# A change to a kernel

A Trainium2 kernel in Tile for eight cores. Each change is traced through the code before it is run; then its result is given, and at the end why.

## The inputs

From the reference program:

~~~python
kernel_name = 'mk_decoder_postln_d1_seqx_r4_565eb8'
~~~

The reference program's inputs, by name, type and shape, before any split over the cores:

~~~text
x: bfloat16 [8, 512, 256]
ctx_1024: bfloat16 [8, 512, 256]
L0_attn_Wq: bfloat16 [256, 256]
L0_attn_bq: bfloat16 [256]
L0_attn_Wk: bfloat16 [256, 64]
L0_attn_bk: bfloat16 [64]
L0_attn_Wv: bfloat16 [256, 64]
L0_attn_bv: bfloat16 [64]
L0_attn_Wo: bfloat16 [256, 256]
L0_attn_bo: bfloat16 [256]
L0_xattn_W_Q: bfloat16 [16, 256, 64]
L0_xattn_W_K: bfloat16 [16, 256, 64]
L0_xattn_W_V: bfloat16 [16, 256, 64]
L0_xattn_W_O: bfloat16 [16, 64, 256]
L0_xattn_b_Q: bfloat16 [16, 64]
L0_xattn_b_K: bfloat16 [16, 64]
L0_xattn_b_V: bfloat16 [16, 64]
L0_xattn_b_O: bfloat16 [256]
L0_ffn_gate_w: bfloat16 [256, 64]
L0_ffn_shared_gate_w: bfloat16 [256, 1]
L0_ffn_shared_gate_up_w: bfloat16 [256, 1024]
L0_ffn_shared_down_w: bfloat16 [512, 256]
L0_ffn_expert_gate_up_w: bfloat16 [64, 256, 256]
L0_ffn_expert_down_w: bfloat16 [64, 128, 256]
~~~

## The kernel

This version passes the check below. Parts that the changes do not touch are left out, as marked.

~~~python
import numpy as np
import concourse.bass as bass
from concourse import mybir
from concourse.libnrt import PhysicalAddress
from concourse.replica_groups import get_dma_mask_from_physical, logical_to_physical_core_id
BF = mybir.dt.bfloat16
F32 = mybir.dt.float32
I32 = mybir.dt.int32
AF = mybir.ActivationFunctionType
ALU = mybir.AluOpType
AX = mybir.AxisListType.X
GROUPS = [list(range(8))]
MAGIC = 12582912.0
_ALL = ("core_a", "core_b", "hbm")
DUMP = None
def input_shard_spec():
    return {
        "x": (_ALL, None, None),
        "ctx_1024": (_ALL, None, None),
        "L0_ffn_expert_gate_up_w": (_ALL, None, None),
        "L0_ffn_expert_down_w": (_ALL, None, None),
    }
def to_first(logical, rank):
    me = logical_to_physical_core_id(logical, 0)
    there = logical_to_physical_core_id(logical - logical % 8 + rank, 0)
    return there, get_dma_mask_from_physical(me, there)
def _constants():
    p = np.arange(128)
    ident = np.eye(128, dtype=np.float32)
    negge = -(p[:, None] >= p[None, :]).astype(np.float32)
    ones = np.ones((128, 128), np.float32)
    neg4k = -4096 * ident
    reset = np.ones((128, 8, 32), np.float32)
    reset[:, :, 0] = 0
    iolo = np.broadcast_to(np.arange(16)[:, None], (16, 8)).reshape(1, 128)
    iohi = np.broadcast_to(np.arange(8)[:, None], (8, 8)).reshape(1, 64)
    dmask = (p[:, None] % 8 == np.arange(8)[None, :]).astype(np.float32)
    lomask = (p[:, None] // 8 == np.arange(16)[None, :]).astype(np.float32)
    e128 = np.broadcast_to((2048 - 128 * np.arange(8))[:, None], (8, 32)).reshape(1, 256)
    own = 128 * np.arange(8)[None, :] + p[:, None] + 128
    pcol = p[:, None].astype(np.float32)
    parts = dict(ident=ident, neg4k=neg4k, negge=negge, ones=ones, dmask=dmask, lomask=lomask,
                 iolo=np.broadcast_to(iolo, (128, 128)), iohi=np.broadcast_to(iohi, (128, 64)))
    parts32 = dict(reset=reset.reshape(128, 256), e128=np.broadcast_to(e128, (128, 256)), own=own, pcol=pcol,
                   ident=ident)
    return parts, parts32
def kernel(tc, ins, outs):
# ... lines 48 to 50 left out
    V, S, G, T, SY = nc.vector, nc.scalar, nc.gpsimd, nc.tensor, nc.sync
    out = outs[0]
    I = lambda n: ins[n]
    with ExitStack() as es:
        cp = es.enter_context(tc.tile_pool(name="const", bufs=1))
        wk = es.enter_context(tc.tile_pool(name="work", bufs=2))
        att = ExitStack()
        apool = att.enter_context(tc.tile_pool(name="attn", bufs=1))
        cur = {"p": apool}
        keep = {"wS", "sgl", "x2r", "x2b", "x2T", "gw", "sgu", "sdn", "egu", "edn", "zeros", "nhalf", "k16", "k32", "io", "eps"}
        pp = att.enter_context(tc.tile_pool(name="probs", bufs=6))
        ps = es.enter_context(tc.tile_pool(name="ps_s", bufs=2, space=bass.MemoryType.PSUM))
        pa = es.enter_context(tc.tile_pool(name="ps_a", bufs=2, space=bass.MemoryType.PSUM))
        pm = es.enter_context(tc.tile_pool(name="ps_m", bufs=2, space=bass.MemoryType.PSUM))
        dr = es.enter_context(tc.tile_pool(name="dram", bufs=1, space=bass.MemoryType.DRAM))
        def ct(name, shape, dt=BF):
            return (cp if name in keep else cur["p"]).tile(shape, dt, name=name)
        def load(name, shape, src, dt=BF, eng=None):
            t = ct(name, shape, dt)
            (eng or SY).dma_start(out=t[:], in_=src)
            return t
        def dump(name, ap):
            if DUMP is not None:
                DUMP(nc, name, ap)
# ... lines 75 to 82 left out
        k16 = ct("k16", [128, n16])
        k32 = ct("k32", [128, n32], F32)
# ... lines 85 to 94 left out
        K16, o = {}, 0
# ... lines 96 to 98 left out
        K32, o = {}, 0
# ... lines 100 to 105 left out
        G.dma_start(out=br[0:4, :].rearrange("g (h c) -> g h c", c=32)[:, :, 0:16],
                    in_=I("L0_attn_bq")[:].rearrange("(h g d) -> g h d", h=4, g=4))
        G.dma_start(out=br[4:5, :].rearrange("g (h c) -> g h c", c=32)[:, :, 0:16],
                    in_=I("L0_attn_bk")[:].rearrange("(g h d) -> g h d", g=1, h=4))
# ... lines 110 to 118 left out
        KT = ct("KT", [128, 16, 512])
# ... lines 120 to 123 left out
        WK = ct("WK", [128, 2, 16, 64])
# ... lines 125 to 127 left out
        WV = ct("WV", [128, 2, 16, 64])
# ... lines 129 to 131 left out
        WQ = ct("WQ", [128, 2, 16, 64])
# ... lines 133 to 136 left out
        WO = load("WO", [128, 8, 256], I("L0_xattn_W_O")[:, :, :].rearrange("(a b) e d -> (b e) a d", b=2))
        bO = load("bO", [128, 256], I("L0_xattn_b_O")[:].partition_broadcast(128), eng=G)
        gw = ct("gw", [128, 2, 65])
# ... lines 140 to 142 left out
        sgu = load("sgu", [128, 2, 1024], I("L0_ffn_shared_gate_up_w")[:, :].rearrange("(a p) n -> p a n", p=128))
        sdn = load("sdn", [128, 4, 256], I("L0_ffn_shared_down_w")[:, :].rearrange("(a p) n -> p a n", p=128))
        SY.dma_start(out=k32[:], in_=d32[:, :])
        SY.dma_start(out=k16[:, 128:], in_=d16[:, 128:])
        egu = load("egu", [128, 8, 2, 256], I("L0_ffn_expert_gate_up_w")[:, :, :].rearrange("e (a p) n -> p e a n", p=128))
        edn = load("edn", [128, 8, 256], I("L0_ffn_expert_down_w")[:, :, :].rearrange("e p n -> p e n"))
        ydram = dr.tile([4096, 256], BF, name="ydram")
        xtab = dr.tile([4096, 256], BF, name="xtab")
        zeros = ct("zeros", [128, 2048])
# ... lines 152 to 154 left out
        eps = ct("eps", [128, 1], F32)
        V.memset(eps[:], 1e-5)
        nhalf = ct("nhalf", [128, 4], F32)
        V.memset(nhalf[:], -0.5)
        def ln_stats(src, name):
            st = wk.tile([128, 6], F32, name=name + "_st")
            V.bn_stats(out=st[:], in_=src)
            mv = wk.tile([128, 2], F32, name=name + "_mv")
            V.bn_aggr(out=mv[:], in_=st[:])
            ve = wk.tile([128, 1], F32, name=name + "_ve")
            V.tensor_scalar(out=ve[:], in0=mv[:, 1:2], scalar1=1e-5, scalar2=None, op0=ALU.add)
            rs = wk.tile([128, 1], F32, name=name + "_rs")
            G.tensor_tensor(out=rs[:], in0=ve[:], in1=nhalf[:, 0:1], op=ALU.pow)
            return mv, rs
        def ln_apply(dst, src, mv, rs):
            V.tensor_scalar(out=dst, in0=src, scalar1=mv[:, 0:1], scalar2=rs[:], op0=ALU.subtract, op1=ALU.mult)
        def layernorm(src, dsts, name):
            mv, rs = ln_stats(src, name)
            for d in dsts:
                ln_apply(d, src, mv, rs)
# ... lines 175 to 184 left out
        VA = ct("VA", [128, 4, 16, 65])
        V.memset(VA[:, :, :, 64:65], 1.0)
        QT = ct("QT", [128, 8, 512])
        Z2 = ct("Z2", [128, 4, 16, 64])
        x2r = ct("x2r", [128, 4, 256], F32)
        x2b = ct("x2b", [128, 4, 256])
        x2T = ct("x2T", [128, 2, 512])
        rl = ct("rl", [128, 2, 4, 16, 1], F32)
        def transpose_in(src, dst, a, pool, act=False):
            t = pool.tile([128, 512], BF, name="m")
            for i in range(4):
                T.transpose(t[:, i * 128:(i + 1) * 128], src[:, i, a * 128:(a + 1) * 128], ident)
            if act:
                S.activation(out=dst[:, a, :], in_=t[:], func=AF.Copy)
            else:
                V.tensor_copy(out=dst[:, a, :], in_=t[:])
        def bias2():
            t = pm.tile([128, 32], BF, name="m")
            T.transpose(t[:], br2[:], ident[0:32, 0:32])
            V.tensor_copy(out=bcol2[:], in_=t[:])
        def q1proj(g, hf, pool, act=False):
            t = pool.tile([128, 256], F32, name="m")
            for a in range(2):
                T.matmul(t[:], wqp[:, a, g, :, :], xT[:, a, hf * 256:(hf + 1) * 256], start=a == 0, stop=a == 1)
            o = qT[:, g, hf * 256:(hf + 1) * 256]
            if act:
                S.activation(out=o, in_=t[:], func=AF.Identity, bias=bcols[:, g:g + 1])
            else:
                V.tensor_scalar(out=o, in0=t[:], scalar1=bcols[:, g:g + 1], scalar2=None, op0=ALU.add)
        def v1proj():
            t = pm.tile([128, 4, 64], F32, name="m")
            for kb in range(4):
                for a in range(2):
                    T.matmul(t[:, kb, :], xT[:, a, kb * 128:(kb + 1) * 128], wv[:, a, :], start=a == 0, stop=a == 1)
            V.tensor_tensor(out=va[:, :, :, 0:16], in0=t[:].rearrange("p k (h d) -> p k h d", h=4),
                            in1=bv[:].rearrange("p (o h d) -> p o h d", o=1, h=4).to_broadcast([128, 4, 4, 16]), op=ALU.add)
        open_ = {}
        def kproj(hp, a, pool):
            if a == 0:
                open_["k", hp] = pool.tile([128, 512], F32, name="m")
            t = open_["k", hp]
            T.matmul(t[:], WK[:, a, 2 * hp:2 * hp + 2, :], cT[:, a, :], start=a == 0, stop=a == 1)
            if a == 1:
                kt = wk.tile([128, 512], BF, name="kt")
                V.tensor_scalar(out=kt[:], in0=t[:], scalar1=bcol2[:, 8 + hp:9 + hp], scalar2=None, op0=ALU.add)
                for h2 in range(2):
                    r = slice(64 * h2, 64 * h2 + 64)
                    G.tensor_copy(out=KT[r, 2 * hp + h2, :], in_=kt[r, :])
        def vproj(kb, hf, a, pool):
            if a == 0:
                open_["v", kb, hf] = pool.tile([128, 512], F32, name="m")
            t = open_["v", kb, hf]
            T.matmul(t[:], cT[:, a, kb * 128:(kb + 1) * 128], WV[:, a, 8 * hf:8 * hf + 8, :], start=a == 0, stop=a == 1)
            if a == 1:
                V.tensor_tensor(out=VA[:, kb, 8 * hf:8 * hf + 8, 0:64], in0=t[:].rearrange("p (h e) -> p h e", e=64),
                                in1=bV[:, hf * 512:(hf + 1) * 512].rearrange("p (h e) -> p h e", e=64), op=ALU.add)
        def qproj(q0, n, part, half, pool):
            m = 512 // n
            if half == 0:
                open_["q", q0, part] = pool.tile([128, m, n], F32, name="m")
            t = open_["q", q0, part]
            for j in range(half * m // 2, (half + 1) * m // 2):
                hp = part * m + j
                for a in range(2):
                    T.matmul(t[:, j, :], WQ[:, a, 2 * hp:2 * hp + 2, :], x1T[:, a, q0:q0 + n], start=a == 0, stop=a == 1)
            if half == 1:
                V.tensor_tensor(out=QT[:, part * m:part * m + m, q0:q0 + n], in0=t[:],
                                in1=bcol2[:, part * m:part * m + m].rearrange("p (j o) -> p j o", o=1).to_broadcast([128, m, n]), op=ALU.add)
        acc1 = {}
        class Step1:
            lag = 0
            def __init__(self, tiles, g, h0):
                self.tiles, self.g, self.h0 = tiles, g, h0
                self.nq, self.nh = 128 * len(tiles), 2 // len(tiles)
            def scores(self):
                q0 = self.tiles[0] * 128
                st = ps.tile([128, self.nh, 4, self.nq], F32, name="s")
                for h in range(self.nh):
                    for kb in range(4):
                        T.matmul(st[:, h, kb, :], kTp[:, self.h0 + h, kb * 128:(kb + 1) * 128], qT[:, self.g, q0:q0 + self.nq], start=True, stop=True)
                self.p = pp.tile([128, self.nh, 4, self.nq], BF, name="p")
                S.activation(out=self.p[:], in_=st[:], func=AF.Exp, scale=0.25, bias=shift[:])
            def values(self):
                if self.g == 0 and self.h0 == 0:
                    for i in self.tiles:
                        acc1[i] = pa.tile([128, 272], F32, name="acc")
                for h in range(self.nh):
                    c = (self.g * 4 + self.h0 + h) * 17
                    for n_, i in enumerate(self.tiles):
                        for kb in range(4):
                            T.matmul(acc1[i][:, c:c + 17], self.p[:, h, kb, n_ * 128:(n_ + 1) * 128], va[:, kb, self.h0 + h, :],
                                     start=kb == 0, stop=kb == 3)
        class Step2:
            lag = 1
            def __init__(self, tiles, hp):
                self.tiles, self.hp = tiles, hp
                self.base = tiles[0] * 128
                self.pieces, o = [], 0
                for kb in range(tiles[-1] + 1):
                    q0 = max(0, kb * 128 - self.base)
                    self.pieces.append((kb, q0, 128 * len(tiles) - q0, o))
                    o += 128 * len(tiles) - q0
                self.o = o
            def scores(self):
                st = ps.tile([128, 2, 512], F32, name="s")
                self.p = p = pp.tile([128, 2, 512], BF, name="p")
# ... lines 291 to 301 left out
            def values(self):
                nt = len(self.tiles)
                per = 2 // nt
                if self.hp % per == 0:
                    acc1["c"] = pa.tile([128, nt, 2 * per, 65], F32, name="acc")
# ... lines 307 to 321 left out
        def sl(i):
            return slice(i * 128, (i + 1) * 128) if isinstance(i, int) else bass.ds(i * 128, 128)
        def kk(i):
            return i if isinstance(i, int) else "loop"
        def row(t, i):
            return t[:, i, :] if isinstance(i, int) else t[:, bass.ds(i, 1), :].rearrange("p o h -> p (o h)")
        def post1a(i):
            a3 = acc1[i][:].rearrange("p (h c) -> p h c", c=17)
            V.reciprocal(out=rl[:, 0, i], in_=a3[:, :, 16:17])
            z = wk.tile([128, 16, 16], BF, name="z1")
            V.tensor_tensor(out=z[:], in0=a3[:, :, 0:16], in1=rl[:, 0, i].to_broadcast([128, 16, 16]), op=ALU.mult)
            post1t(z, i)
        def post1t(z, i):
            zf = z[:].rearrange("p h d -> p (h d)")
            t = pm.tile([128, 2, 128], BF, name="m")
            for a in range(2):
                T.transpose(t[:, a, :], zf[:, a * 128:(a + 1) * 128], ident)
            tmp["zT", kk(i)] = wk.tile([128, 2, 128], BF, name="zT1")
            V.tensor_copy(out=tmp["zT", kk(i)][:], in_=t[:])
        def post1b(i):
            o_ = pm.tile([128, 256], F32, name="m")
            for a in range(2):
                T.matmul(o_[:], tmp["zT", kk(i)][:, a, :], wo[:, a, :], start=a == 0, stop=a == 1)
            pre = wk.tile([128, 256], F32, name="pre")
            V.tensor_tensor(out=pre[:], in0=o_[:], in1=row(xb, i), op=ALU.add)
            tmp["x", kk(i)] = wk.tile([128, 256], BF, name="x1b")
            layernorm(pre[:], [tmp["x", kk(i)][:], row(x1r, i)], "ln1")
            G.tensor_tensor(out=row(x1r, i), in0=row(x1r, i), in1=bO[:], op=ALU.add)
        def post1c(i):
            t = pm.tile([128, 2, 128], BF, name="m")
            for a in range(2):
                T.transpose(t[:, a, :], tmp["x", kk(i)][:, a * 128:(a + 1) * 128], ident)
            V.tensor_copy(out=x1T[:, :, sl(i)], in_=t[:])
        def post2a(i):
            post2t(Z2[:, i, :, :].rearrange("p h e -> p (h e)"), i)
        def post2t(zf, i):
            t = pm.tile([128, 8, 128], BF, name="m")
            for a in range(8):
                T.transpose(t[:, a, :], zf[:, a * 128:(a + 1) * 128], ident)
            tmp["zT", kk(i)] = wk.tile([128, 8, 128], BF, name="zT2")
            V.tensor_copy(out=tmp["zT", kk(i)][:], in_=t[:])
        def post2b(i):
            o_ = pm.tile([128, 256], F32, name="m")
            for a in range(8):
                T.matmul(o_[:], tmp["zT", kk(i)][:, a, :], WO[:, a, :], start=a == 0, stop=a == 7)
            pre = wk.tile([128, 256], F32, name="pre")
            V.tensor_tensor(out=pre[:], in0=o_[:], in1=row(x1r, i), op=ALU.add)
            tmp["pre", kk(i)] = pre[:], *ln_stats(pre[:], "ln1")
        def post2n(i):
            ln_apply(row(x2b, i), *tmp["pre", kk(i)])
        def post2r(i):
            ln_apply(row(x2r, i), *tmp["pre", kk(i)])
        z3T = ct("z3T", [128, 8, 128])
        def post2c(i, act=False):
            t = pm.tile([128, 2, 128], BF, name="m")
            for a in range(2):
                T.transpose(t[:, a, :], row(x2b, i)[:, a * 128:(a + 1) * 128], ident)
            if act:
                S.activation(out=x2T[:, :, sl(i)], in_=t[:], func=AF.Copy)
            else:
                V.tensor_copy(out=x2T[:, :, sl(i)], in_=t[:])
        wS = ct("wS", [128, 8, 4, 8])
        sgl = ct("sgl", [128, 4, 1], F32)
        def gate_l(i):
            lg = tmp["lg", kk(i)] = pm.tile([128, 65], F32, name="m")
            for a in range(2):
                T.matmul(lg[:], x2T[:, a, sl(i)], gw[:, a, :], start=a == 0, stop=a == 1)
        def gate_x(i):
            lg = tmp["lg", kk(i)]
            m8 = wk.tile([128, 8], F32, name="m8")
            V.max(out=m8[:], in_=lg[:, 0:64])
            nm = wk.tile([128, 1], F32, name="nm")
            V.tensor_scalar(out=nm[:], in0=m8[:, 0:1], scalar1=-1.0, scalar2=None, op0=ALU.mult)
            ex = wk.tile([128, 64], F32, name="ex")
            S.activation(out=ex[:], in_=lg[:, 0:64], func=AF.Exp, bias=nm[:])
            mk = wk.tile([128, 64], F32, name="mk")
            V.tensor_scalar(out=mk[:], in0=lg[:, 0:64], scalar1=m8[:, 7:8], scalar2=1.0, op0=ALU.is_ge, op1=ALU.subtract)
            S.activation(out=row(sgl, i), in_=lg[:, 64:65], func=AF.Copy)
            tmp["g", kk(i)] = ex, mk
        def gate_n(i):
            ex, mk = tmp["g", kk(i)]
            sm = wk.tile([128, 1], F32, name="sm")
            V.scalar_tensor_tensor(out=ex[:], in0=mk[:], scalar=1.0, in1=ex[:], op0=ALU.add, op1=ALU.mult, accum_out=sm[:])
            V.reciprocal(out=sm[:], in_=sm[:])
            w = wS[:, :, i, :] if isinstance(i, int) else wS[:, :, bass.ds(i, 1), :].rearrange("p s o e -> p (s o) e")
            V.scalar_tensor_tensor(out=w, in0=ex[:].rearrange("p (s e) -> p s e", s=8), scalar=sm[:],
                                   in1=mk[:].rearrange("p (s e) -> p s e", s=8), op0=ALU.mult, op1=ALU.add)
        def gate_a(i):
            gate_l(i)
            gate_x(i)
            gate_n(i)
        flag = ct("flag", [1, 1], I32)
        ok = ct("ok", [128, 128])
        def in_range(c0, c1):
            r = rl[:].rearrange("p a i h o -> p (a i h o)")[:, c0:c1]
            V.tensor_scalar(out=ok[:, c0:c1], in0=r, scalar1=1e-30, scalar2=None, op0=ALU.is_ge)
            V.scalar_tensor_tensor(out=ok[:, c0:c1], in0=r, scalar=1e25, in1=ok[:, c0:c1], op0=ALU.is_le, op1=ALU.mult)
        def count():
            cnt = wk.tile([128, 1], BF, name="cnt")
            with nc.allow_low_precision("whole numbers up to 128"):
                V.tensor_reduce(out=cnt[:], in_=ok[:], axis=AX, op=ALU.add)
            return cnt
        def check(cnt):
            t = pm.tile([1, 1], F32, name="m")
            T.matmul(t[:], cnt[:], K16["ones"][:, 0:1], start=True, stop=True)
            V.tensor_scalar(out=flag[:], in0=t[:], scalar1=16383.5, scalar2=None, op0=ALU.is_lt)
        def head_max(src, scale):
            mx = apool.tile([128, 1], F32, name="mx")
            V.tensor_reduce(out=mx[:], in_=src, axis=AX, op=ALU.max)
            V.tensor_scalar(out=mx[:], in0=mx[:], scalar1=-scale, scalar2=None, op0=ALU.mult)
            p = apool.tile([128, 512], BF, name="pf")
            S.activation(out=p[:], in_=src, func=AF.Exp, scale=scale, bias=mx[:])
            t = pm.tile([128, 4, 128], BF, name="m")
            for kb in range(4):
                T.transpose(t[:, kb, :], p[:, kb * 128:(kb + 1) * 128], ident)
            pT = apool.tile([128, 4, 128], BF, name="pT")
            V.tensor_copy(out=pT[:], in_=t[:])
            return pT
        def with_row_max(o3):
            zz = apool.tile([128, 16, 16], BF, name="zz")
            with tc.For_i(0, 4) as i:
                with tc.For_i(0, 16) as hd:
                    acc = pm.tile([128, 17], F32, name="m")
                    st = pa.tile([128, 512], F32, name="acc")
# ... lines 446 to 449 left out
                    r = apool.tile([128, 1], F32, name="rf")
# ... lines 451 to 455 left out
            with tc.For_i(0, 8) as hp:
                t = pm.tile([128, 512], F32, name="m")
# ... lines 458 to 460 left out
            ki = apool.tile([128, 512], I32, name="ki")
            G.iota(ki[:], pattern=[[1, 512]], base=0, channel_multiplier=0)
            kf = apool.tile([128, 512], F32, name="kf")
            V.tensor_copy(out=kf[:], in_=ki[:])
            qi = apool.tile([128, 4], I32, name="qi")
            G.iota(qi[:], pattern=[[128, 4]], base=0, channel_multiplier=1)
            qf = apool.tile([128, 4], F32, name="qf")
            V.tensor_copy(out=qf[:], in_=qi[:])
            z2 = apool.tile([128, 16, 64], BF, name="z2")
            with tc.For_i(0, 4) as i:
                hide = apool.tile([128, 512], F32, name="hide")
                V.tensor_scalar(out=hide[:], in0=kf[:], scalar1=qf[:, bass.ds(i, 1)], scalar2=-3e38, op0=ALU.is_gt, op1=ALU.mult)
                with tc.For_i(0, 16) as hd:
                    acc = pm.tile([128, 65], F32, name="m")
                    st = pa.tile([128, 512], F32, name="acc")
                    T.matmul(st[:], QT[:].rearrange("p a q -> p (a q)")[:, bass.ds((hd & 14) * 256 + i * 128, 128)], row(KT, hd), start=True, stop=True)
                    sm_ = apool.tile([128, 512], F32, name="scf")
# ... lines 478 to 481 left out
                    r = apool.tile([128, 1], F32, name="rf2")
# ... lines 483 to 487 left out
                pre = wk.tile([128, 256], F32, name="pre")
# ... lines 489 to 493 left out
        def at(n, f, *a):
            fill.setdefault(n, []).append((f, a))
# ... lines 496 to 503 left out
        def halves(n, f, *a):
            at(n, f, *a, 0, pm)
            at(n + 1, f, *a, 1, pm)
# ... lines 507 to 545 left out
        if True:
# ... lines 547 to 549 left out
            t = pa.tile([128, 32], BF, name="acc")
# ... lines 551 to 554 left out
            tk = pa.tile([128, 512], F32, name="acc")
            for a in range(2):
                T.matmul(tk[:], wkp[:, a, :, :], xT[:, a, :], start=a == 0, stop=a == 1)
            def kpad(h):
                r = slice(32 * h, 32 * h + 32)
                V.tensor_scalar(out=kTp[r, h, :], in0=tk[r, :], scalar1=bcols[r, 4:5], scalar2=None, op0=ALU.add)
# ... lines 561 to 567 left out
            for i in range(4):
                G.tensor_tensor(out=xb[:, i, :], in0=x_sb[:, i, :], in1=bo[:], op=ALU.add)
            io = ct("io", [128, 1024], mybir.dt.int16)
            G.iota(io[:], pattern=[[1, 1024]], base=128, channel_multiplier=0, allow_small_or_imprecise_dtypes=True)
            late = []
            tail = ExitStack()
            for n, s_ in enumerate(steps):
                if n + 2 < len(steps):
                    steps[n + 2].scores()
                if s_.lag:
                    late.append(s_)
                    if len(late) > 2:
                        late.pop(0).values()
                else:
# ... lines 582 to 588 left out
            def heads(a0, a1, pool, name):
                t = pool.tile([128, 8, 128], BF, name=name)
                for a in range(a0, a1):
                    T.transpose(t[:, a, :], z3[:, a * 128:(a + 1) * 128], ident)
                return t
# ... lines 594 to 597 left out
            o3 = ps.tile([128, 256], F32, name="s")[:]
# ... lines 599 to 609 left out
            pre = wk.tile([128, 256], F32, name="pre")
# ... lines 611 to 623 left out
        cur["p"] = es.enter_context(tc.tile_pool(name="moe", bufs=1, reuse_waits="tile"))
# ... lines 625 to 633 left out
        def shared_up(f):
            st = ps.tile([128, 2, 512], F32, name="s")
            for u in range(2):
                for a in range(2):
                    T.matmul(st[:, u, :], sgu[:, a, u * 512 + f * 128:u * 512 + (f + 1) * 128], x2T[:, a, :], start=a == 0, stop=a == 1)
            sg = wk.tile([128, 512], F32, name="sg")
            S.activation(out=sg[:], in_=st[:, 0, :], func=AF.Tanh, scale=0.5)
            return f, st, sg
        def shared_gate(f, st, sg):
            V.scalar_tensor_tensor(out=sg[:], in0=sg[:], scalar=1.0, in1=st[:, 0, :], op0=ALU.add, op1=ALU.mult)
            V.tensor_tensor(out=act_s[:, f, :], in0=st[:, 1, :], in1=sg[:], op=ALU.mult)
        base = ct("base", [128, 4, 256], F32)
        sgs = ct("sgs", [128, 4, 1], F32)
        def shared_out():
            S.activation(out=sgs[:], in_=sgl[:], func=AF.Tanh, scale=0.5)
            V.tensor_scalar(out=sgs[:], in0=sgs[:], scalar1=1.0, scalar2=0.25, op0=ALU.add, op1=ALU.mult)
            for i in range(4):
                t = pm.tile([128, 256], F32, name="m")
                for f in range(4):
                    T.matmul(t[:], act_s[:, f, i * 128:(i + 1) * 128], sdn[:, f, :], start=f == 0, stop=f == 3)
                V.scalar_tensor_tensor(out=base[:, i, :], in0=t[:], scalar=sgs[:, i, :], in1=x2r[:, i, :], op0=ALU.mult, op1=ALU.add)
        late = [shared_up(0), shared_up(1)]
        shared_gate(*late.pop(0))
        mask = ct("mask", [128, 8, 32])
        V.tensor_scalar(out=mask[:], in0=wb[:].rearrange("p q e -> p e q"), scalar1=0.0, scalar2=None, op0=ALU.is_ge)
        shared_gate(*late.pop(0))
        mflat = mask[:].rearrange("p e q -> p (e q)")
        cu = pm.tile([128, 2, 256], F32, name="m")
        T.matmul(cu[:, 0, :], K16["ones"], mflat, start=True, stop=True)
        T.matmul(cu[:, 1, :], K16["negge"], mflat, start=True, stop=False)
        T.matmul(cu[:, 1, :], K16["neg4k"], mflat, start=False, stop=True)
        late = [shared_up(2), shared_up(3)]
        sc = ct("sc", [128, 256], F32)
        V.tensor_tensor_scan(out=sc[:], data0=K32["reset"], data1=cu[:, 0, :], initial=0.0, op0=ALU.mult, op1=ALU.add)
        pos = ct("pos", [128, 8, 32], F32)
        pf = pos[:].rearrange("p e q -> p (e q)")
        V.scalar_tensor_tensor(out=pf, in0=cu[:, 1, :], scalar=4096.0, in1=sc[:], op0=ALU.add, op1=ALU.add)
        key = ct("key", [128, 8, 32], F32)
        kf = key[:].rearrange("p e q -> p (e q)")
        V.tensor_tensor(out=kf, in0=K32["e128"], in1=pf, op=ALU.subtract)
        hi = ct("hi", [128, 8, 32], F32)
        hf_ = hi[:].rearrange("p e q -> p (e q)")
        V.tensor_scalar(out=hf_, in0=pf, scalar1=-7.5, scalar2=0.0625, op0=ALU.add, op1=ALU.mult)
        V.scalar_tensor_tensor(out=kf, in0=pf, scalar=128.0, in1=kf, op0=ALU.is_lt, op1=ALU.mult)
        V.tensor_scalar(out=hf_, in0=hf_, scalar1=MAGIC, scalar2=MAGIC, op0=ALU.add, op1=ALU.subtract)
        L = ct("L", [128, 32], F32)
        V.tensor_reduce(out=L[:], in_=key[:].rearrange("p e q -> p q e"), axis=AX, op=ALU.max)
        hb = ct("hb", [128, 32, 8])
        V.tensor_copy(out=hb[:], in_=hi[:].rearrange("p e q -> p q e"))
        eh = ct("eh", [128, 32], F32)
        V.tensor_scalar(out=eh[:], in0=L[:], scalar1=-1.0 / 128, scalar2=(2048 - 63.5) / 128, op0=ALU.mult, op1=ALU.add)
        lob = ct("lob", [128, 32, 8])
        V.scalar_tensor_tensor(out=lob[:], in0=hi[:].rearrange("p e q -> p q e"), scalar=-16.0,
                               in1=pos[:].rearrange("p e q -> p q e"), op0=ALU.mult, op1=ALU.add)
        V.tensor_scalar(out=eh[:], in0=eh[:], scalar1=MAGIC, scalar2=MAGIC, op0=ALU.add, op1=ALU.subtract)
        ohl = ct("ohl", [128, 32, 16, 8])
        oh = ct("oh", [128, 32, 8, 8])
        rhs = ct("rhs", [128, 4, 32, 64])
        ix = pm.tile([128, 4, 8, 8], F32, name="m")
        NQ = 8
        chh = ct("chh", [128, 32], F32)
        hv = ct("hv", [128, 2, 32, 8])
        def hot_hi(qs):
            V.tensor_tensor(out=oh[:, qs], in0=hb[:, qs].rearrange("p q (o e) -> p q o e", o=1).to_broadcast([128, NQ, 8, 8]),
                            in1=K16["iohi"].rearrange("p (o l e) -> p o l e", o=1, l=8).to_broadcast([128, NQ, 8, 8]), op=ALU.is_equal)
            S.activation(out=rhs[:, 0, qs].rearrange("p q f -> p (q f)"), in_=oh[:, qs].rearrange("p q l e -> p (q l e)"),
                         func=AF.Copy, scale=K32["pcol"])
        hot_hi(slice(0, NQ))
        V.scalar_tensor_tensor(out=chh[:], in0=eh[:], scalar=128.0, in1=L[:], op0=ALU.mult, op1=ALU.add)
        V.tensor_scalar(out=hv[:, 0, :, :], in0=eh[:].rearrange("p (q o) -> p q o", o=1).to_broadcast([128, 32, 8]),
                        scalar1=1.0, scalar2=None, op0=ALU.add)
        V.tensor_scalar(out=hv[:, 1, :, :], in0=chh[:].rearrange("p (q o) -> p q o", o=1).to_broadcast([128, 32, 8]),
                        scalar1=-1.0, scalar2=2048.0, op0=ALU.mult, op1=ALU.add)
        for q0 in range(0, 32, NQ):
            qs = slice(q0, q0 + NQ)
            if q0:
                hot_hi(qs)
            for v in (3, 2):
                (G if v == 3 else V).tensor_tensor(out=rhs[:, v, qs].rearrange("p q (l e) -> p q l e", l=8), in0=oh[:, qs],
                                in1=hv[:, v - 2, qs].rearrange("p q (o e) -> p q o e", o=1).to_broadcast([128, NQ, 8, 8]), op=ALU.mult)
            V.tensor_tensor(out=rhs[:, 1, qs].rearrange("p q (l e) -> p q l e", l=8), in0=oh[:, qs],
                            in1=wb[:, qs].rearrange("p q (o e) -> p q o e", o=1).to_broadcast([128, NQ, 8, 8]), op=ALU.mult)
            V.tensor_tensor(out=ohl[:, qs], in0=lob[:, qs].rearrange("p q (o e) -> p q o e", o=1).to_broadcast([128, NQ, 16, 8]),
                            in1=K16["iolo"].rearrange("p (o l e) -> p o l e", o=1, l=16).to_broadcast([128, NQ, 16, 8]), op=ALU.is_equal)
            for q in range(q0, q0 + NQ):
                T.matmul(ix[:].rearrange("p v l e -> p v (l e)"), ohl[:, q], rhs[:, :, q, :], start=q == 0, stop=q == 31)
        below = ct("below", [128, 8, 32])
        V.tensor_scalar(out=below[:].rearrange("p e q -> p (e q)"), in0=sc[:], scalar1=K32["pcol"], scalar2=None, op0=ALU.is_le)
        rr = ct("rr", [128, 8, 1], F32)
        V.tensor_reduce(out=rr[:], in_=below[:], axis=AX, op=ALU.add)
        rt = ct("rt", [128, 8], F32)
        tf = rr[:].rearrange("p e o -> p (e o)")
        V.tensor_scalar(out=tf, in0=tf, scalar1=31.0, scalar2=None, op0=ALU.min)
        V.tensor_scalar(out=rt[:], in0=tf, scalar1=-1.5, scalar2=0.25, op0=ALU.add, op1=ALU.mult)
        V.tensor_scalar(out=rt[:], in0=rt[:], scalar1=MAGIC, scalar2=MAGIC, op0=ALU.add, op1=ALU.subtract)
        V.scalar_tensor_tensor(out=rt[:], in0=rt[:], scalar=508.0, in1=tf, op0=ALU.mult, op1=ALU.add)
        dm = ct("dm", [128, 32, 8], F32)
        red = ct("red", [128, 32, 1], F32)
        lh2 = ct("lh2", [128, 32, 16])
        ixf = ix[:].rearrange("p v l e -> p (v l) e")
        def collect(v0, v1, pool, name):
            r, n = slice(8 * v0, 8 * v1), 8 * (v1 - v0)
            V.tensor_tensor(out=dm[:, r], in0=ixf[:, r], in1=K16["dmask"].rearrange("p (o e) -> p o e", o=1).to_broadcast([128, n, 8]), op=ALU.mult)
            V.tensor_reduce(out=red[:, r], in_=dm[:, r], axis=AX, op=ALU.add)
            V.tensor_tensor(out=lh2[:, r], in0=red[:, r].to_broadcast([128, n, 16]),
                            in1=K16["lomask"].rearrange("p (o l) -> p o l", o=1).to_broadcast([128, n, 16]), op=ALU.mult)
            t = pool.tile([128, 4, 8], F32, name=name)
            for v in range(v0, v1):
                T.matmul(t[:, v, :], lh2[:, v * 8:(v + 1) * 8, :], K16["dmask"], start=True, stop=True)
            return t
        mt = collect(0, 1, pa, "acc")
        rowi = ct("rowi", [128, 8], I32)
        V.scalar_tensor_tensor(out=rowi[:], in0=mt[:, 0, :], scalar=4.0, in1=rt[:], op0=ALU.mult, op1=ALU.add)
        rr2 = ct("rr2", [128, 8], F32)
        V.scalar_tensor_tensor(out=rr2[:], in0=mt[:, 0, :], scalar=4.0, in1=rt[:], op0=ALU.mult, op1=ALU.add)
        mt = collect(1, 4, pm, "m")
        meta = ct("meta", [128, 4, 8], F32)
        V.tensor_copy(out=meta[:, 1:4, :], in_=mt[:, 1:4, :])
        wh = ct("wh", [128, 8], F32)
        V.tensor_scalar(out=wh[:], in0=meta[:, 1, :], scalar1=0.5, scalar2=None, op0=ALU.mult)
        hc = ct("hc", [128, 8], F32)
        V.scalar_tensor_tensor(out=hc[:], in0=meta[:, 2, :], scalar=128.0, in1=meta[:, 3, :], op0=ALU.mult, op1=ALU.add)
        ish = ct("ish", [128, 8], F32)
        V.tensor_tensor(out=ish[:], in0=hc[:], in1=K32["own"], op=ALU.is_equal)
        V.scalar_tensor_tensor(out=ish[:], in0=ish[:], scalar=-65536.0, in1=rr2[:], op0=ALU.mult, op1=ALU.add)
        scat = ct("scat", [128, 8], I32)
        V.tensor_scalar(out=scat[:], in0=ish[:], scalar1=65536.0, scalar2=None, op0=ALU.add)
        cmb = ct("cmb", [128, 8, 1024])
        xs = ct("xs", [128, 8, 256])
        xsT = ct("xsT", [128, 8, 2, 128])
        oe = ct("oe", [128, 8, 256])
        for e in range(7, -1, -1):
            G.indirect_dma_start(out=xs[:, e, :], out_offset=None, in_=xtab[:],
                                 in_offset=bass.IndirectOffsetOnAxis(ap=rowi[:, e:e + 1], axis=0))
        for e in range(7, -1, -1):
            V.tensor_scalar(out=cmb[:, e, 0:128 * (e + 1)], in0=io[:, 0:128 * (e + 1)], scalar1=hc[:, e:e + 1], scalar2=wh[:, e:e + 1],
                            op0=ALU.is_equal, op1=ALU.mult)
            if e == 6:
                shared_gate(*late[0])
        shared_gate(*late[1])
        tail.close()
# ... lines 775 to 777 left out
        def spread(e1):
            t = pm.tile([128, 2, 2, 128], BF, name="m")
            for k in range(2):
                for a in range(2):
                    T.transpose(t[:, k, a, :], xs[:, e1 - k, a * 128:(a + 1) * 128], ident)
            S.activation(out=xsT[:, 7 - e1:9 - e1], in_=t[:], func=AF.Copy)
        def up(e1):
            gps = pa.tile([128, 2, 2, 128], F32, name="acc")
            for u in range(2):
                for k in range(2):
                    for a in range(2):
                        T.matmul(gps[:, u, k, :], egu[:, e1 - k, a, u * 128:(u + 1) * 128], xsT[:, 7 - e1 + k, a, :], start=a == 0, stop=a == 1)
            sg = wk.tile([128, 256], F32, name="sge")
            gf = gps[:, 0].rearrange("p e c -> p (e c)")
            S.activation(out=sg[:], in_=gf, func=AF.Tanh, scale=0.5)
            V.scalar_tensor_tensor(out=sg[:], in0=sg[:], scalar=1.0, in1=gf, op0=ALU.add, op1=ALU.mult)
            gates[e1] = wk.tile([128, 2, 128], BF, name="ac")
            V.tensor_tensor(out=gates[e1][:].rearrange("p e c -> p (e c)"), in0=gps[:, 1].rearrange("p e c -> p (e c)"), in1=sg[:], op=ALU.mult)
        def down(e1):
            t = pm.tile([128, 2, 256], F32, name="m")
            for k in range(2):
                T.matmul(t[:, k, :], gates[e1][:, k, :], edn[:, e1 - k, :], start=True, stop=True)
            S.activation(out=oe[:, 7 - e1:9 - e1, :], in_=t[:], func=AF.Copy)
        part_ = {}
        def merge(e1, src):
            if src == 7:
                part_[e1] = [ps.tile([128, 2, 512], F32, name="s")]
            t = part_[e1][0]
            for k in range(2):
                for e in (src, src - 1):
                    if e >= e1 - k:
                        T.matmul(t[:, k, 0:256], cmb[:, e, (e1 - k) * 128:(e1 - k + 1) * 128], oe[:, 7 - e, :], start=e == 7, stop=e == e1 - k)
            if src == e1:
                for k in range(2):
                    h = e1 - k
                    V.tensor_copy(out=yh[:, 7 - h, :], in_=t[:, k, 0:256])
                    sc_ = G.indirect_dma_start(out=ydram[:], out_offset=bass.IndirectOffsetOnAxis(ap=scat[:, h:h + 1], axis=0),
                                               in_=yh[:, 7 - h, :], in_offset=None, bounds_check=4095, oob_is_err=False)
                    for q in scs:
                        tc.declare_no_dep(sc_.ins, q.ins, reason="rows are disjoint")
                    scs.append(sc_)
        spread(7)
        up(7)
        spread(5)
        up(5)
        spread(3)
        down(7)
        up(3)
        merge(7, 7)
# ... lines 827 to 841 left out
        t = ps.tile([128, 512], F32, name="s")
        for r in range(18):
            T.matmul(t[:], ident, yh[:, 6:8, :].rearrange("p e h -> p (e h)"), start=True, stop=True)
        ya = ct("ya", [128, 8, 4, 256])
        fin = ct("fin", [128, 4, 256])
# ... lines 847 to 850 left out
        with tc.collective(replica_groups=GROUPS, shared_outs=[ya[:], fall[:]], sems=8) as cc:
            ns = []
            for i in range(4):
                ns.append(cc.remote_dma_broadcast_einops(ya[:, :, i], yin[:, i * 256:(i + 1) * 256], remote_sem=cc.sems[i], rearrange="R (S p) f -> S p R f"))
                for q in scs:
                    tc.add_manual_dep(cc.last_trigger.ins, q.ins.name,
                                      mybir.DependencyInfo(mybir.DependencyClass.Sync, mybir.DependencyReason.DATA), reason="scattered rows")
            norm = []
            def send(i):
                b, mv, rs = norm[i]
                V.reciprocal(out=rs[:], in_=rs[:])
                ln_apply(fin[:, i], b, mv, rs)
            for i in range(4):
                cc.wait_inc(cc.sems[i], ns[i], acquire=[ya[:, :, i]])
                t = pa.tile([128, 256], F32, name="acc")
# ... lines 866 to 869 left out
                st = wk.tile([128, 6], F32, name="l3s")
                V.bn_stats(out=st[:], in_=b)
                if i:
                    send(i - 1)
                mv = wk.tile([128, 2], F32, name="l3m")
                V.bn_aggr(out=mv[:], in_=st[:])
                rs = wk.tile([128, 1], F32, name="l3r")
                S.activation(out=rs[:], in_=mv[:, 1:2], func=AF.Sqrt, bias=eps[:])
                norm.append((b, mv, rs))
            send(3)
            for arm in tc.SwitchCoreId([mybir.EngineType.Pool, mybir.EngineType.SP], n=128):
                rank = arm.logical % 8
# ... lines 882 to 896 left out
~~~

## The check

Each version is built for the chip and then run in the instruction-level simulator with its race detector on. The run must end, and the outputs must be finite and agree with the reference within bounds. A version can fail by a data race, a semaphore race, a deadlock, NaN or inf, wrong values, a read of memory that it has not written, or a refusal by the build. The simulator fills memory that was never written with NaN and refuses most reads of bytes that still belong to an earlier tile. Tile gives a tile its slot at its first write; tiles of one tag take their slots in the order in which the code first writes them, while other ready work may be reordered; a deadlock over slots is found when the kernel is built. The race detector takes semaphore waits and drains, with what follows from them, as order. Queue order serves between TensorE's matmuls and transposes, except in the row-tile case below; on another engine it does not order a compute instruction's write after an earlier compute instruction's read, whatever the distance. It also counts as data races, when nothing orders them, two engines on one PSUM bank and 32-partition quadrant, reads included; two matmuls from different row tiles of one tiling mode into one bank and quadrant; and two Pool instructions in which different Q7 cores both read or both write the same 16 partitions, the cores being counted from each operand's start partition. A wait on an engine's compute instruction covers its earlier compute instructions. Most reads of SBUF or PSUM bytes last written under another tensor's name are refused, padding included.

## Change 1, to the kernel above

~~~diff
--- before.py
+++ after.py
@@ -6,6 +6,7 @@
 BF = mybir.dt.bfloat16
 F32 = mybir.dt.float32
 I32 = mybir.dt.int32
+FP = mybir.dt.float16
 AF = mybir.ActivationFunctionType
 ALU = mybir.AluOpType
 AX = mybir.AxisListType.X
@@ -33,10 +34,10 @@
     reset = np.ones((128, 8, 32), np.float32)
     reset[:, :, 0] = 0
     iolo = np.broadcast_to(np.arange(16)[:, None], (16, 8)).reshape(1, 128)
-    iohi = np.broadcast_to(np.arange(8)[:, None], (8, 8)).reshape(1, 64)
+    iohi = np.broadcast_to(16 * np.arange(8)[:, None], (8, 8)).reshape(1, 64)
     dmask = (p[:, None] % 8 == np.arange(8)[None, :]).astype(np.float32)
     lomask = (p[:, None] // 8 == np.arange(16)[None, :]).astype(np.float32)
-    e128 = np.broadcast_to((2048 - 128 * np.arange(8))[:, None], (8, 32)).reshape(1, 256)
+    e128 = np.broadcast_to((2040.5 - 128 * np.arange(8))[:, None], (8, 32)).reshape(1, 256)
     own = 128 * np.arange(8)[None, :] + p[:, None] + 128
     pcol = p[:, None].astype(np.float32)
     parts = dict(ident=ident, neg4k=neg4k, negge=negge, ones=ones, dmask=dmask, lomask=lomask,
@@ -57,7 +58,7 @@
         att = ExitStack()
         apool = att.enter_context(tc.tile_pool(name="attn", bufs=1))
         cur = {"p": apool}
-        keep = {"wS", "sgl", "x2r", "x2b", "x2T", "gw", "sgu", "sdn", "egu", "edn", "zeros", "nhalf", "k16", "k32", "io", "eps"}
+        keep = {"wS", "sgl", "x2r", "x2b", "x2T", "gw", "sgu", "sdn", "egu", "edn", "zeros", "nhalf", "k16", "k32", "io", "eps", "dmf"}
         pp = att.enter_context(tc.tile_pool(name="probs", bufs=6))
         ps = es.enter_context(tc.tile_pool(name="ps_s", bufs=2, space=bass.MemoryType.PSUM))
         pa = es.enter_context(tc.tile_pool(name="ps_a", bufs=2, space=bass.MemoryType.PSUM))
@@ -569,6 +570,8 @@
                 G.tensor_tensor(out=xb[:, i, :], in0=x_sb[:, i, :], in1=bo[:], op=ALU.add)
             io = ct("io", [128, 1024], mybir.dt.int16)
             G.iota(io[:], pattern=[[1, 1024]], base=128, channel_multiplier=0, allow_small_or_imprecise_dtypes=True)
+            dmf = ct("dmf", [128, 8], FP)
+            G.tensor_copy(out=dmf[:], in_=K16["dmask"])
             late = []
             tail = ExitStack()
             for n, s_ in enumerate(steps):
@@ -640,7 +643,11 @@
             S.activation(out=sg[:], in_=st[:, 0, :], func=AF.Tanh, scale=0.5)
             return f, st, sg
         def shared_gate(f, st, sg):
+            shared_gate1(f, st, sg)
+            shared_gate2(f, st, sg)
+        def shared_gate1(f, st, sg):
             V.scalar_tensor_tensor(out=sg[:], in0=sg[:], scalar=1.0, in1=st[:, 0, :], op0=ALU.add, op1=ALU.mult)
+        def shared_gate2(f, st, sg):
             V.tensor_tensor(out=act_s[:, f, :], in0=st[:, 1, :], in1=sg[:], op=ALU.mult)
         base = ct("base", [128, 4, 256], F32)
         sgs = ct("sgs", [128, 4, 1], F32)
@@ -653,64 +660,51 @@
                     T.matmul(t[:], act_s[:, f, i * 128:(i + 1) * 128], sdn[:, f, :], start=f == 0, stop=f == 3)
                 V.scalar_tensor_tensor(out=base[:, i, :], in0=t[:], scalar=sgs[:, i, :], in1=x2r[:, i, :], op0=ALU.mult, op1=ALU.add)
         late = [shared_up(0), shared_up(1)]
-        shared_gate(*late.pop(0))
+        shared_gate1(*late[0])
         mask = ct("mask", [128, 8, 32])
         V.tensor_scalar(out=mask[:], in0=wb[:].rearrange("p q e -> p e q"), scalar1=0.0, scalar2=None, op0=ALU.is_ge)
-        shared_gate(*late.pop(0))
+        shared_gate2(*late.pop(0))
         mflat = mask[:].rearrange("p e q -> p (e q)")
         cu = pm.tile([128, 2, 256], F32, name="m")
         T.matmul(cu[:, 0, :], K16["ones"], mflat, start=True, stop=True)
         T.matmul(cu[:, 1, :], K16["negge"], mflat, start=True, stop=False)
         T.matmul(cu[:, 1, :], K16["neg4k"], mflat, start=False, stop=True)
-        late = [shared_up(2), shared_up(3)]
+        late.append(shared_up(2))
         sc = ct("sc", [128, 256], F32)
         V.tensor_tensor_scan(out=sc[:], data0=K32["reset"], data1=cu[:, 0, :], initial=0.0, op0=ALU.mult, op1=ALU.add)
         pos = ct("pos", [128, 8, 32], F32)
         pf = pos[:].rearrange("p e q -> p (e q)")
-        V.scalar_tensor_tensor(out=pf, in0=cu[:, 1, :], scalar=4096.0, in1=sc[:], op0=ALU.add, op1=ALU.add)
+        V.scalar_tensor_tensor(out=pf, in0=cu[:, 1, :], scalar=4088.5, in1=sc[:], op0=ALU.add, op1=ALU.add)
         key = ct("key", [128, 8, 32], F32)
         kf = key[:].rearrange("p e q -> p (e q)")
-        V.tensor_tensor(out=kf, in0=K32["e128"], in1=pf, op=ALU.subtract)
-        hi = ct("hi", [128, 8, 32], F32)
-        hf_ = hi[:].rearrange("p e q -> p (e q)")
-        V.tensor_scalar(out=hf_, in0=pf, scalar1=-7.5, scalar2=0.0625, op0=ALU.add, op1=ALU.mult)
-        V.scalar_tensor_tensor(out=kf, in0=pf, scalar=128.0, in1=kf, op0=ALU.is_lt, op1=ALU.mult)
-        V.tensor_scalar(out=hf_, in0=hf_, scalar1=MAGIC, scalar2=MAGIC, op0=ALU.add, op1=ALU.subtract)
+        G.tensor_tensor(out=kf, in0=K32["e128"], in1=pf, op=ALU.subtract)
+        hb = ct("hb", [128, 32, 8], FP)
+        V.tensor_scalar(out=hb[:], in0=pos[:].rearrange("p e q -> p q e"), scalar1=16 * MAGIC, scalar2=16 * MAGIC, op0=ALU.add, op1=ALU.subtract)
+        lob = ct("lob", [128, 32, 8], FP)
+        V.scalar_tensor_tensor(out=lob[:], in0=pos[:].rearrange("p e q -> p q e"), scalar=7.5, in1=hb[:], op0=ALU.add, op1=ALU.subtract)
         L = ct("L", [128, 32], F32)
-        V.tensor_reduce(out=L[:], in_=key[:].rearrange("p e q -> p q e"), axis=AX, op=ALU.max)
-        hb = ct("hb", [128, 32, 8])
-        V.tensor_copy(out=hb[:], in_=hi[:].rearrange("p e q -> p q e"))
-        eh = ct("eh", [128, 32], F32)
-        V.tensor_scalar(out=eh[:], in0=L[:], scalar1=-1.0 / 128, scalar2=(2048 - 63.5) / 128, op0=ALU.mult, op1=ALU.add)
-        lob = ct("lob", [128, 32, 8])
-        V.scalar_tensor_tensor(out=lob[:], in0=hi[:].rearrange("p e q -> p q e"), scalar=-16.0,
-                               in1=pos[:].rearrange("p e q -> p q e"), op0=ALU.mult, op1=ALU.add)
-        V.tensor_scalar(out=eh[:], in0=eh[:], scalar1=MAGIC, scalar2=MAGIC, op0=ALU.add, op1=ALU.subtract)
-        ohl = ct("ohl", [128, 32, 16, 8])
-        oh = ct("oh", [128, 32, 8, 8])
-        rhs = ct("rhs", [128, 4, 32, 64])
-        ix = pm.tile([128, 4, 8, 8], F32, name="m")
+        ohl = ct("ohl", [128, 32, 16, 8], FP)
+        oh = ct("oh", [128, 32, 8, 8], FP)
+        rhs = ct("rhs", [128, 3, 32, 64], FP)
+        ix = pm.tile([128, 3, 8, 8], F32, name="m")
         NQ = 8
-        chh = ct("chh", [128, 32], F32)
-        hv = ct("hv", [128, 2, 32, 8])
+        hv = ct("hv", [128, 32, 8], FP)
         def hot_hi(qs):
             V.tensor_tensor(out=oh[:, qs], in0=hb[:, qs].rearrange("p q (o e) -> p q o e", o=1).to_broadcast([128, NQ, 8, 8]),
                             in1=K16["iohi"].rearrange("p (o l e) -> p o l e", o=1, l=8).to_broadcast([128, NQ, 8, 8]), op=ALU.is_equal)
             S.activation(out=rhs[:, 0, qs].rearrange("p q f -> p (q f)"), in_=oh[:, qs].rearrange("p q l e -> p (q l e)"),
                          func=AF.Copy, scale=K32["pcol"])
         hot_hi(slice(0, NQ))
-        V.scalar_tensor_tensor(out=chh[:], in0=eh[:], scalar=128.0, in1=L[:], op0=ALU.mult, op1=ALU.add)
-        V.tensor_scalar(out=hv[:, 0, :, :], in0=eh[:].rearrange("p (q o) -> p q o", o=1).to_broadcast([128, 32, 8]),
-                        scalar1=1.0, scalar2=None, op0=ALU.add)
-        V.tensor_scalar(out=hv[:, 1, :, :], in0=chh[:].rearrange("p (q o) -> p q o", o=1).to_broadcast([128, 32, 8]),
-                        scalar1=-1.0, scalar2=2048.0, op0=ALU.mult, op1=ALU.add)
+        V.scalar_tensor_tensor(out=kf, in0=pf, scalar=120.5, in1=kf, op0=ALU.is_lt, op1=ALU.mult)
+        V.tensor_reduce(out=L[:], in_=key[:].rearrange("p e q -> p q e"), axis=AX, op=ALU.max)
+        V.tensor_scalar(out=hv[:], in0=L[:].rearrange("p (q o) -> p q o", o=1).to_broadcast([128, 32, 8]),
+                        scalar1=-1.0, scalar2=2176.0, op0=ALU.mult, op1=ALU.add)
         for q0 in range(0, 32, NQ):
             qs = slice(q0, q0 + NQ)
             if q0:
                 hot_hi(qs)
-            for v in (3, 2):
-                (G if v == 3 else V).tensor_tensor(out=rhs[:, v, qs].rearrange("p q (l e) -> p q l e", l=8), in0=oh[:, qs],
-                                in1=hv[:, v - 2, qs].rearrange("p q (o e) -> p q o e", o=1).to_broadcast([128, NQ, 8, 8]), op=ALU.mult)
+            G.tensor_tensor(out=rhs[:, 2, qs].rearrange("p q (l e) -> p q l e", l=8), in0=oh[:, qs],
+                            in1=hv[:, qs].rearrange("p q (o e) -> p q o e", o=1).to_broadcast([128, NQ, 8, 8]), op=ALU.mult)
             V.tensor_tensor(out=rhs[:, 1, qs].rearrange("p q (l e) -> p q l e", l=8), in0=oh[:, qs],
                             in1=wb[:, qs].rearrange("p q (o e) -> p q o e", o=1).to_broadcast([128, NQ, 8, 8]), op=ALU.mult)
             V.tensor_tensor(out=ohl[:, qs], in0=lob[:, qs].rearrange("p q (o e) -> p q o e", o=1).to_broadcast([128, NQ, 16, 8]),
@@ -727,9 +721,9 @@
         V.tensor_scalar(out=rt[:], in0=tf, scalar1=-1.5, scalar2=0.25, op0=ALU.add, op1=ALU.mult)
         V.tensor_scalar(out=rt[:], in0=rt[:], scalar1=MAGIC, scalar2=MAGIC, op0=ALU.add, op1=ALU.subtract)
         V.scalar_tensor_tensor(out=rt[:], in0=rt[:], scalar=508.0, in1=tf, op0=ALU.mult, op1=ALU.add)
-        dm = ct("dm", [128, 32, 8], F32)
-        red = ct("red", [128, 32, 1], F32)
-        lh2 = ct("lh2", [128, 32, 16])
+        dm = ct("dm", [128, 24, 8], F32)
+        red = ct("red", [128, 24, 1], F32)
+        lh2 = ct("lh2", [128, 24, 16], FP)
         ixf = ix[:].rearrange("p v l e -> p (v l) e")
         def collect(v0, v1, pool, name):
             r, n = slice(8 * v0, 8 * v1), 8 * (v1 - v0)
@@ -737,27 +731,24 @@
             V.tensor_reduce(out=red[:, r], in_=dm[:, r], axis=AX, op=ALU.add)
             V.tensor_tensor(out=lh2[:, r], in0=red[:, r].to_broadcast([128, n, 16]),
                             in1=K16["lomask"].rearrange("p (o l) -> p o l", o=1).to_broadcast([128, n, 16]), op=ALU.mult)
-            t = pool.tile([128, 4, 8], F32, name=name)
+            t = pool.tile([128, 3, 8], F32, name=name)
             for v in range(v0, v1):
-                T.matmul(t[:, v, :], lh2[:, v * 8:(v + 1) * 8, :], K16["dmask"], start=True, stop=True)
+                T.matmul(t[:, v, :], lh2[:, v * 8:(v + 1) * 8, :], dmf[:], start=True, stop=True)
             return t
         mt = collect(0, 1, pa, "acc")
         rowi = ct("rowi", [128, 8], I32)
         V.scalar_tensor_tensor(out=rowi[:], in0=mt[:, 0, :], scalar=4.0, in1=rt[:], op0=ALU.mult, op1=ALU.add)
         rr2 = ct("rr2", [128, 8], F32)
         V.scalar_tensor_tensor(out=rr2[:], in0=mt[:, 0, :], scalar=4.0, in1=rt[:], op0=ALU.mult, op1=ALU.add)
-        mt = collect(1, 4, pm, "m")
-        meta = ct("meta", [128, 4, 8], F32)
-        V.tensor_copy(out=meta[:, 1:4, :], in_=mt[:, 1:4, :])
+        mt = collect(1, 3, pm, "m")
+        shared_gate(*late.pop(0))
+        late.append(shared_up(3))
         wh = ct("wh", [128, 8], F32)
-        V.tensor_scalar(out=wh[:], in0=meta[:, 1, :], scalar1=0.5, scalar2=None, op0=ALU.mult)
+        V.tensor_scalar(out=wh[:], in0=mt[:, 1, :], scalar1=0.5, scalar2=None, op0=ALU.mult)
         hc = ct("hc", [128, 8], F32)
-        V.scalar_tensor_tensor(out=hc[:], in0=meta[:, 2, :], scalar=128.0, in1=meta[:, 3, :], op0=ALU.mult, op1=ALU.add)
+        V.tensor_copy(out=hc[:], in_=mt[:, 2, :])
         ish = ct("ish", [128, 8], F32)
         V.tensor_tensor(out=ish[:], in0=hc[:], in1=K32["own"], op=ALU.is_equal)
-        V.scalar_tensor_tensor(out=ish[:], in0=ish[:], scalar=-65536.0, in1=rr2[:], op0=ALU.mult, op1=ALU.add)
-        scat = ct("scat", [128, 8], I32)
-        V.tensor_scalar(out=scat[:], in0=ish[:], scalar1=65536.0, scalar2=None, op0=ALU.add)
         cmb = ct("cmb", [128, 8, 1024])
         xs = ct("xs", [128, 8, 256])
         xsT = ct("xsT", [128, 8, 2, 128])
@@ -765,13 +756,16 @@
         for e in range(7, -1, -1):
             G.indirect_dma_start(out=xs[:, e, :], out_offset=None, in_=xtab[:],
                                  in_offset=bass.IndirectOffsetOnAxis(ap=rowi[:, e:e + 1], axis=0))
-        for e in range(7, -1, -1):
-            V.tensor_scalar(out=cmb[:, e, 0:128 * (e + 1)], in0=io[:, 0:128 * (e + 1)], scalar1=hc[:, e:e + 1], scalar2=wh[:, e:e + 1],
-                            op0=ALU.is_equal, op1=ALU.mult)
-            if e == 6:
-                shared_gate(*late[0])
-        shared_gate(*late[1])
-        tail.close()
+        def combine(e1):
+            for e in (e1, e1 - 1):
+                V.tensor_scalar(out=cmb[:, e, 0:128 * (e + 1)], in0=io[:, 0:128 * (e + 1)], scalar1=hc[:, e:e + 1], scalar2=wh[:, e:e + 1],
+                                op0=ALU.is_equal, op1=ALU.mult)
+        combine(7)
+        V.scalar_tensor_tensor(out=ish[:], in0=ish[:], scalar=-65536.0, in1=rr2[:], op0=ALU.mult, op1=ALU.add)
+        scat = ct("scat", [128, 8], I32)
+        V.tensor_scalar(out=scat[:], in0=ish[:], scalar1=65536.0, scalar2=None, op0=ALU.add)
+        for g_ in late:
+            shared_gate(*g_)
         yh = ct("yh", [128, 8, 256])
         scs = []
         gates = {}
@@ -818,11 +812,14 @@
                     scs.append(sc_)
         spread(7)
         up(7)
+        combine(5)
         spread(5)
         up(5)
+        combine(3)
         spread(3)
         down(7)
         up(3)
+        combine(1)
         merge(7, 7)
         down(5)
         spread(1)
@@ -839,6 +836,7 @@
         merge(1, 3)
         merge(1, 1)
         shared_out()
+        tail.close()
         t = ps.tile([128, 512], F32, name="s")
         for r in range(18):
             T.matmul(t[:], ident, yh[:, 6:8, :].rearrange("p e h -> p (e h)"), start=True, stop=True)
@@ -867,10 +865,10 @@
                     T.matmul(t[:], ident, ya[:, r, i], start=r == 0, stop=r == 7)
                 b = base[:, i, :]
                 V.tensor_tensor(out=b, in0=t[:], in1=b, op=ALU.add)
+                if i:
+                    send(i - 1)
                 st = wk.tile([128, 6], F32, name="l3s")
                 V.bn_stats(out=st[:], in_=b)
-                if i:
-                    send(i - 1)
                 mv = wk.tile([128, 2], F32, name="l3m")
                 V.bn_aggr(out=mv[:], in_=st[:])
                 rs = wk.tile([128, 1], F32, name="l3r")
~~~

### Trace

1. Hunks in order.
 - `FP = mybir.dt.float16` is added. `iohi` becomes 0, 16, …, 112 (bf16 constants); `e128` becomes 2040.5 − 128e (fp32 constants).
 - `keep` gains "dmf"; `dmf` [128,8] fp16 is copied on Pool from `K16["dmask"]`.
 - `shared_gate` is split in two; `shared_up(3)` is issued at another place (PSUM tag "s", work tag "sg").
 - `pos` is shifted; `key` moves to Pool; `hi`, `eh`, `chh` go; `hb`, `lob`, `ohl`, `oh`, `rhs`, `hv`, `lh2` become fp16; `rhs` and `ix` go from four planes to three.
 - `meta` goes; `wh` and `hc` read PSUM tile `mt`. `ish` and `scat` move. `cmb` is built in pairs by `combine`.
 - `tail.close()` moves after `shared_out()`; `send(i - 1)` moves before `bn_stats`.

2. Is `pos` still right? `cu[:, 1]` holds −(selected tokens on partitions ≥ p) − 4096·mask, so the old sum was the rank r for a selected token and at least 4096 otherwise. With `scalar=4088.5` the tile holds r − 7.5. All values stay below about 8200 in steps of one half, which fp32 holds exactly. `key` is 2040.5 − 128e − (r − 7.5) = 2048 − 128e − r, as before. The filter `scalar=120.5 … is_lt` means r < 128, as before.

3. Does the rounding give 16·hi? `16 * MAGIC` is 1.5·2^27, where an fp32 step is 16. For r = 0, −7.5 rounds to 0; r = 15 gives 7.5, to 0; r = 16 gives 8.5, to 16; r = 127 gives 119.5, to 112. No tie can occur, since a tie needs r = 15.5. The Trainium skill's Vector engine page states fp32 internal compute, so the large intermediate is not squeezed into the fp16 output. `hb` for an unselected token is a multiple of 16 between 4096 and about 8200, exact in fp16.

4. `lob` = (r − 7.5 + 7.5) − 16·hi, that is 0..15. It matches `iolo`. `hb` matches `iohi` only at 0..112; r = 128 gives 128 and an unselected token 4096 or more, so both miss. The one-hots agree with the earlier ones.

5. Does one plane `hv` replace two? Before, `hc` was 128·(eh + 1) + (2048 − 128·eh − L) = 2176 − L. Now `hv` = 2176 − L directly. L lies in 1025..2048 for a token with some in-range slot, so `hv` is 128..1151, exact in fp16. With L = 0 it is 2176, also exact (fp16 steps by 2 there), and such a token has `oh` all zero. An empty slot sums to 0, and neither `io` (from 128) nor `own` (from 128) contains 0.

6. Planes through the matmuls: `ohl` and `rhs` are both fp16; each slot gets one non-zero product, accumulated in fp32. Plane 0 is at most 127, plane 2 at most 1151; both survive `lh2` in fp16 exactly. Plane 1 carries the gate weight, at most 1; fp16 loses digits only on weights below about 6e-5, which contribute almost nothing to the output. `lh2` and `dmf` are both fp16, so that matmul has no mixed operands. `dm`, `red` and `lh2` shrink to 24 = 3·8, and `collect(1, 3)` uses rows 8..24 of `ixf`.

7. Is `dmf` written before its read? The Pool copy is emitted in the attention part, after the load `SY.dma_start(out=k16[:, 128:] …)`. It sits in pool `cp`, which lives to the end, so `att` closing cannot take its bytes. Values 0 and 1 convert exactly.

8. Legality of the rest: `G.tensor_tensor(out=kf …)` reads `K32["e128"]` and `pos`, both SBUF; Pool touches no PSUM. It starts at partition 0 in every operand, so Q7 cores keep to their own partitions. The Vector write to `kf` afterwards depends on that Pool write and Tile places the wait. `hot_hi` for the first block does not need `key`. `hv` is written before the Pool multiply that reads it.

9. PSUM tag "s", two slots: up(0) slot 0, up(1) slot 1. `shared_gate1(*late[0])` then `shared_gate2(*late.pop(0))` finish tile 0 before `late.append(shared_up(2))` takes slot 0. `late` is [1, 2]. After `collect(1, 3)`, `shared_gate(*late.pop(0))` finishes tile 1, and up(3) takes slot 1. The loop `for g_ in late` finishes 2 and 3 before `merge(7, 7)` wants a slot. Tag "sg" follows the same pattern. No cycle, and all four planes of `act_s` are written before `shared_out`.

10. Tag "m": `cu` slot 0, `ix` slot 1, `mt` slot 0 after `pf` and the scan have read `cu`. `spread(7)` takes `ix`'s slot, free once `collect(1, 3)` has read it. `mt` now stays until `wh` and `hc` read it; both are issued before `spread(5)` wants its slot. Only `mt[:, 1]` and `mt[:, 2]` are read, the two planes written; the first `mt` on "acc" is read only at plane 0. Each Vector instruction there has one PSUM input.

11. Does any merge read an unwritten `cmb`? `combine(7)` writes e = 7, 6; `combine(5)`, `combine(3)`, `combine(1)` are all emitted before `merge(7, 7)`. A merge reads `cmb[:, e]` in column block e1 − k ≤ e, inside 0:128·(e + 1). `scat` is written before the first `up`, and the first scatter comes in `merge(7, 7)`.

12. Do removed names survive? `hi`, `eh`, `chh`, `meta` have no printed use left. The space falls: `rhs` loses 4 KiB per partition, `hi` 1 KiB, the others more; `dmf` adds 32 bytes, padding included.

13. `tail.close()` is moved. What `tail` holds is in left-out lines. Nothing printed after the old position opens a pool before the new one; the printed tiles go to pools opened earlier. A pool kept longer could press on space, but no printed line shows that.

14. Last hunk: at i = 1, `send(0)` now runs after the add on `base[:, 1]`. It reads `norm[0]`, whose `rs` was written in trip 0. Tags `l3m` and `l3r` have two slots and allocate for trip 1 after that. `send(3)` stays last. The work written to `fin` is the same.

15. Weighed: the arithmetic, slots and order hold in every printed place. The riskiest new access is the fp16 round and subtract, closed by `scalar1=16 * MAGIC` with fp32 compute; the unseen `tail` remains the residual doubt. The forecast is a pass.

Verdict before the run: it passes the check (chance of passing: 80 in 100).

### Result

The version passed the check.

## Why change 1 passed

A near version deadlocked:

~~~text
concourse.bass_interp.DeadlockException: Deadlock detected!
Core 0, ins I-2013, BassTilePoolBoundary (release boundary of pool attn) from kernel.py::626 deadlocked waiting for instruction I-2153, InstMatmult from kernel.py::736 to complete in instruction I-2013
Core 0, ins I-2013, BassTilePoolBoundary (release boundary of pool attn) from kernel.py::626 deadlocked waiting for instruction I-2154, InstMatmult from kernel.py::736 to complete in instruction I-2013
Core 0, ins I-2013, BassTilePoolBoundary (release boundary of pool attn) from kernel.py::626 deadlocked waiting for instruction I-3293, BassTileRelease from test.py::544 to start in instruction I-2013
[cut]
~~~

From that version to this one:

~~~diff
--- before.py
+++ after.py
@@ -59,5 +59,5 @@
         apool = att.enter_context(tc.tile_pool(name="attn", bufs=1))
         cur = {"p": apool}
-        keep = {"wS", "sgl", "x2r", "x2b", "x2T", "gw", "sgu", "sdn", "egu", "edn", "zeros", "nhalf", "k16", "k32", "io", "eps"}
+        keep = {"wS", "sgl", "x2r", "x2b", "x2T", "gw", "sgu", "sdn", "egu", "edn", "zeros", "nhalf", "k16", "k32", "io", "eps", "dmf"}
         pp = att.enter_context(tc.tile_pool(name="probs", bufs=6))
         ps = es.enter_context(tc.tile_pool(name="ps_s", bufs=2, space=bass.MemoryType.PSUM))
~~~

The easiest place to break is the home of `dmf`. `ct` picks its pool by name: `(cp if name in keep else cur["p"])`. When `dmf` is made, `cur["p"]` is the attention pool, while its readers, the matmuls on `dmf[:]` in `collect`, come after `cur["p"]` has become the "moe" pool.

The near version differs only in lacking "dmf" in `keep`, so there the tile lay in pool attn. Its run stopped with "release boundary of pool attn" (I-2013) waiting for InstMatmult I-2153 and I-2154. Both come from line 736, which, counted from the hunk header, is the matmul in `collect` that reads `dmf[:]`. A pool's boundary cannot pass until every accessor of its tiles is done. Those matmuls need `lh2`, a tile made after the switch to "moe", and so likely need what the boundary gives up. That would close the cycle. The rule, that a release depends on all accessors of the tile, is stated for Tile and shown by the message.

With "dmf" in `keep` the tile comes from `const`, entered on `es`, and no attention boundary waits for its readers. The arithmetic holds too: `16 * MAGIC` steps by 16 in fp32, and the slots of tag "s" are read out before they are taken again.

On a chip. No chip run of this version is shown, and a pass in the simulator leaves that open.

The trace in hindsight. The forecast was right. Step 7 decided it: `dmf` "sits in pool `cp`, which lives to the end, so `att` closing cannot take its bytes". The near run shows that the danger was a wait at the pool boundary, a deadlock, not lost bytes; the line named is still the one that closes it.

Step 5 holds at "With L = 0 it is 2176 … such a token has `oh` all zero". `key` is zero only where `pf` reaches 120.5, and 2048 − 128e − r stays positive for r < 128, so L = 0 means no expert with r < 128, and `oh` is indeed all zero: the claim stands on recount. 

Step 13 rested on left-out lines; the pass settles that the later `tail.close()` builds.

To carry over. When a change adds a tile made while one pool is current but read after that pool is closed, check which pool its name selects: a late reader holds the pool's release boundary, and if that reader needs the space that follows, the build deadlocks.
